# A change to a kernel

A Trainium2 kernel in Tile for eight cores. Each change is traced through the code before it is run; then its result is given, and at the end why.

## The reference

~~~python
import numpy as np
import jax
import jax.numpy as jnp
def _softmax(x, axis=-1):
    return jax.nn.softmax(x, axis=axis)
def _gelu(x):
    return jax.nn.gelu(x, approximate=True)
def _silu(x):
    return jax.nn.silu(x)
def _sigmoid(x):
    return jax.nn.sigmoid(x)
def _layernorm(x, axis=-1, eps=1e-05):
    m = jnp.mean(x, axis=axis, keepdims=True)
    v = jnp.var(x, axis=axis, keepdims=True)
    return (x - m) / jnp.sqrt(v + eps)
def _scatter_add(tgt, idx, src, axis=0):
    return tgt.at[idx].add(src)
def _segment_sum(src, seg, n):
    return jax.ops.segment_sum(src, seg, n)
kernel_name = 'mk_prb_d1_jaxref_r4_01d94d'
def setup_float32(seed: int=0):
    np.random.seed(seed)
    _w = jnp.asarray
    def _L0_attn_setup():
        import jax, jax.numpy as jnp
        import numpy as np
        B, N, E, H = (2, 512, 256, 8)
        HID = 256
        D = HID // H
        EPS = 1e-08
        def rms_norm(x, scale):
            rms = jnp.linalg.norm(x, axis=-1, keepdims=True) * x.shape[-1] ** (-0.5)
            return scale * (x / (rms + EPS))
        key = jax.random.key(0)
        ks = jax.random.split(key, 12)
        s = 0.02
        return {'x': jax.random.normal(ks[0], (B, N, E), jnp.float32), 'Wq': jax.random.normal(ks[1], (HID, E), jnp.float32) * s, 'bq': jnp.zeros((HID,), jnp.float32), 'Wk': jax.random.normal(ks[2], (HID, E), jnp.float32) * s, 'bk': jnp.zeros((HID,), jnp.float32), 'Wv': jax.random.normal(ks[3], (HID, E), jnp.float32) * s, 'bv': jnp.zeros((HID,), jnp.float32), 'Wu': jax.random.normal(ks[4], (HID, E), jnp.float32) * s, 'bu': jnp.zeros((HID,), jnp.float32), 'Wo': jax.random.normal(ks[5], (E, HID), jnp.float32) * s, 'bo': jnp.zeros((E,), jnp.float32), 'scale': jnp.ones((HID,), jnp.float32)}
    _L0_attn_in = _L0_attn_setup()
    def _L0_ffn_setup():
        import jax, jax.numpy as jnp
        import numpy as np
        B, T, D, E, H = (8, 512, 256, 8, 64)
        LN_EPS = 1e-05
        key = jax.random.key(0)
        ks = jax.random.split(key, 4)
        return {'x': jax.random.normal(ks[0], (B, T, D), dtype=jnp.float32), 'Wg': jax.random.normal(ks[1], (E, D), dtype=jnp.float32) * 0.02, 'ln_scale': jnp.ones((E, D), dtype=jnp.float32), 'ln_bias': jnp.zeros((E, D), dtype=jnp.float32), 'W1': jax.random.normal(ks[2], (E, D, H), dtype=jnp.float32) * 0.02, 'b1': jnp.zeros((E, H), dtype=jnp.float32), 'W2': jax.random.normal(ks[3], (E, H, D), dtype=jnp.float32) * 0.02, 'b2': jnp.zeros((E, D), dtype=jnp.float32)}
    _L0_ffn_in = _L0_ffn_setup()
    _d = {'L0_attn_x': _L0_attn_in['x'], 'L0_attn_Wq': _L0_attn_in['Wq'], 'L0_attn_bq': _L0_attn_in['bq'], 'L0_attn_Wk': _L0_attn_in['Wk'], 'L0_attn_bk': _L0_attn_in['bk'], 'L0_attn_Wv': _L0_attn_in['Wv'], 'L0_attn_bv': _L0_attn_in['bv'], 'L0_attn_Wu': _L0_attn_in['Wu'], 'L0_attn_bu': _L0_attn_in['bu'], 'L0_attn_Wo': _L0_attn_in['Wo'], 'L0_attn_bo': _L0_attn_in['bo'], 'L0_attn_scale': _L0_attn_in['scale'], 'L0_ffn_Wg': _L0_ffn_in['Wg'], 'L0_ffn_ln_scale': _L0_ffn_in['ln_scale'], 'L0_ffn_ln_bias': _L0_ffn_in['ln_bias'], 'L0_ffn_W1': _L0_ffn_in['W1'], 'L0_ffn_b1': _L0_ffn_in['b1'], 'L0_ffn_W2': _L0_ffn_in['W2'], 'L0_ffn_b2': _L0_ffn_in['b2']}
    _x0 = _d['L0_attn_x']
    _d['L0_attn_x'] = jax.random.normal(jax.random.fold_in(jax.random.key(0), 1), (2, 2048, 256), dtype=_x0.dtype)
    del _x0
    return _d
def reference_float32(L0_attn_x, L0_attn_Wq, L0_attn_bq, L0_attn_Wk, L0_attn_bk, L0_attn_Wv, L0_attn_bv, L0_attn_Wu, L0_attn_bu, L0_attn_Wo, L0_attn_bo, L0_attn_scale, L0_ffn_Wg, L0_ffn_ln_scale, L0_ffn_ln_bias, L0_ffn_W1, L0_ffn_b1, L0_ffn_W2, L0_ffn_b2):
    def _L0_attn_ref(x, Wq, bq, Wk, bk, Wv, bv, Wu, bu, Wo, bo, scale):
        import jax, jax.numpy as jnp
        import numpy as np
        B, N, E, H = (2, 512, 256, 8)
        HID = 256
        D = HID // H
        EPS = 1e-08
        def rms_norm(x, scale):
            rms = jnp.linalg.norm(x, axis=-1, keepdims=True) * x.shape[-1] ** (-0.5)
            return scale * (x / (rms + EPS))
        n = x.shape[-2]
        q = x @ Wq.T + bq
        u = x @ Wu.T + bu
        k = x @ Wk.T + bk
        v = x @ Wv.T + bv
        u = jax.nn.silu(u)
        v = jax.nn.silu(v)
        to_heads = lambda t: t.reshape(*t.shape[:-1], H, D).swapaxes(-3, -2)
        q, k, v = map(to_heads, (q, k, v))
        q = jax.nn.elu(q)
        k = jax.nn.elu(k)
        mask = jnp.tril(jnp.ones((n, n), q.dtype))
        energy = jnp.einsum('bhnd,bhmd->bhnm', q, k) * mask
        out = jnp.einsum('bhnm,bhmd->bhnd', energy, v)
        out = out.swapaxes(-3, -2).reshape(*x.shape[:-1], HID)
        out = rms_norm(out, scale)
        out = u * out
        return out @ Wo.T + bo
    def _L0_ffn_ref(x, Wg, ln_scale, ln_bias, W1, b1, W2, b2):
        import jax, jax.numpy as jnp
        import numpy as np
        B, T, D, E, H = (8, 512, 256, 8, 64)
        LN_EPS = 1e-05
        Bs, Ts, Ds = x.shape
        xt = x.reshape(Bs * Ts, Ds)
        logits = xt @ Wg.T
        top1 = jnp.argmax(logits, axis=-1)
        mu = jnp.mean(xt, axis=-1, keepdims=True)
        var = jnp.mean(jnp.square(xt - mu), axis=-1, keepdims=True)
        xhat = (xt - mu) * jax.lax.rsqrt(var + LN_EPS)
        n_experts = Wg.shape[0]
        def body(y, p):
            s_e, b_e, w1, bb1, w2, bb2, eid = p
            h = jax.nn.gelu((xhat * s_e + b_e) @ w1 + bb1, approximate=False)
            out = h @ w2 + bb2
            mask = (top1 == eid)[:, None].astype(out.dtype)
            return (y + mask * out, None)
        y0 = jnp.zeros_like(xt)
        y, _ = jax.lax.scan(body, y0, (ln_scale, ln_bias, W1, b1, W2, b2, jnp.arange(n_experts)))
        return y.reshape(Bs, Ts, Ds)
    x = L0_attn_x
    xn = _layernorm(x, axis=-1)
    x = x + _L0_attn_ref(xn, L0_attn_Wq, L0_attn_bq, L0_attn_Wk, L0_attn_bk, L0_attn_Wv, L0_attn_bv, L0_attn_Wu, L0_attn_bu, L0_attn_Wo, L0_attn_bo, L0_attn_scale) + _L0_ffn_ref(xn, L0_ffn_Wg, L0_ffn_ln_scale, L0_ffn_ln_bias, L0_ffn_W1, L0_ffn_b1, L0_ffn_W2, L0_ffn_b2)
    return x
_drawn_inputs = setup_float32
def setup_float32(seed=0):
    import zlib
    import numpy as np
    out = dict(_drawn_inputs(seed))
    spreads = {'L0_attn_bq': (0.0, 0.596),
     'L0_attn_bk': (0.0, 0.1),
     'L0_attn_bv': (0.0, 0.1),
     'L0_attn_bu': (0.0, 0.446),
     'L0_attn_bo': (0.0, 0.1),
     'L0_attn_scale': (1.0, 0.6),
     'L0_ffn_ln_scale': (1.0, 0.6),
     'L0_ffn_ln_bias': (0.0, 2.0),
     'L0_ffn_b1': (0.0, 0.8),
     'L0_ffn_b2': (0.0, 0.1)}
    factors = {}
    for name, (base, spread) in spreads.items():
        noise = np.random.default_rng([zlib.crc32(name.encode()), seed]).standard_normal(out[name].shape)
        drawn = base * np.exp(spread * noise) if base else spread * noise
        out[name] = jnp.asarray(drawn.astype(out[name].dtype))
    for name, factor in factors.items():
        out[name] = (out[name] * factor).astype(out[name].dtype)
    return out
def setup_inputs():
    return {k: jnp.asarray(v).astype(jnp.bfloat16) for k, v in setup_float32(0).items()}
def reference(**inputs):
    out = reference_float32(**{k: v.astype(jnp.float32) for k, v in inputs.items()})
    return jax.tree.map(lambda v: v.astype(jnp.bfloat16), out)
~~~

## The kernel

This version passes the check below. Lines that stand in the diff are not repeated here, as marked.

~~~python
import concourse.bass as bass
from concourse import mybir
from concourse.masks import make_identity
from concourse.replica_groups import get_cc_xor_peer_info
BF = mybir.dt.bfloat16
F32 = mybir.dt.float32
ENG = mybir.EngineType
ACT = mybir.ActivationFunctionType
OP = mybir.AluOpType
AX = mybir.AxisListType
PSUM = bass.MemoryType.PSUM
BIG = -1.0e30
def input_shard_spec():
    return {"L0_attn_x": ("core_a", ("core_b", "hbm"), None)}
def kernel(tc, ins, outs):
    nc = tc.nc
    out = outs[0]
# ... lines 18 to 91 stand in the diff
            xn = T("xn", [128, 4, 256])
            xT = T("xT", [128, 2, 512])
# ... lines 94 to 102 stand in the diff
                    for h in range(2):
                        nc.tensor.transpose(p[:, h, blk(a)], w[n][:, a, blk(h)], ident[:])
                return p
            def xtrans(src, pr):
                p = tpt([128, 2, 256])
                for i in range(2):
# ... lines 109 to 207 stand in the diff
                        p = get_cc_xor_peer_info(arm.logical, r ^ s)
                        cc.remote_dma(
# ... lines 210 to 225 stand in the diff
                            for j in range(4):
                                js = slice(32 * j, 32 * j + 32)
# ... lines 228 to 237 stand in the diff
                def attend(pr):
                    for i in range(2):
                        for g in range(2):
                            for j in range(4):
                                nc.tensor.matmul(
                                    po[pr][32 * j : 32 * j + 32, g, blk(i)],
# ... lines 244 to 278 stand in the diff
                for t in range(4):
                    nc.vector.scalar_tensor_tensor(lg[:, t], sw[:], mv[:, t, 0:1], pl[:, t], OP.mult, OP.add)
                mx = T("mx", [128, 4], F32)
                oh = T("oh", [128, 4, 8])
                bc = lambda a: a[:, :, None].to_broadcast([128, 4, 8])
                tie = T("tie", [128, 4, 8], F32)
                for e in range(8):
                    nc.gpsimd.memset(tie[:, :, e], float(8 - e))
                nc.vector.tensor_reduce(mx[:], lg[:], AX.X, OP.max)
                nc.vector.tensor_tensor(lg[:], lg[:], bc(mx), OP.is_equal)
# ... lines 289 to 362 stand in the diff
                def experts_out(pr):
                    p = mm([128, 2, 256])
                    for i in range(2):
                        t = 2 * pr + i
                        for m in range(4):
# ... lines 368 to 383 stand in the diff
                    for arm in tc.SwitchCoreId([ENG.Pool, ENG.SP], n=128):
                        r = arm.logical % 8
                        if r:
                            p = get_cc_xor_peer_info(arm.logical, r)
                            for t in ts:
                                cc.remote_dma(
                                    recv[:, t, r - 1, :], res[:, t], remote_sem=cc.sems[t],
                                    pid=p.peer_pid, routing_id=p.peer_routing_id, dma_engine_mask=p.peer_dma_mask,
                                )
                        else:
                            for t in ts:
                                cc.wait_inc(cc.sems[t], 3 * 16 + 4 * 8, acquire=[recv[:, t]])
                            for t in ts:
# ... lines 397 to 408 stand in the diff
~~~

## The check

Each version is built for the chip and then run in the instruction-level simulator with its race detector on. The run must end, and the outputs must be finite and agree with the reference within bounds. A version can fail by a data race, a semaphore race, a deadlock, NaN or inf, wrong values, a read of memory that it has not written, or a refusal by the build. The simulator fills memory that was never written with NaN and refuses most reads of bytes that still belong to an earlier tile. Tile gives a tile its slot at its first write; tiles of one tag take their slots in the order in which the code first writes them, while other ready work may be reordered; a deadlock over slots is found when the kernel is built.

## Change 1, to the kernel above

~~~diff
--- before.py
+++ after.py
@@ -18,74 +18,64 @@
     I = {k.replace("L0_", ""): v for k, v in ins.items()}
     with (
         tc.sbuf_pool(name="sb", bufs=1) as sb,
-        tc.tile_pool(name="tp", bufs=2, space=PSUM) as tp,
-        tc.tile_pool(name="mm", bufs=4, space=PSUM) as mmp,
+        nc.allow_low_precision(reason="sums of 3 or 4 terms, rounded once to bf16"),
+        tc.tile_pool(name="mm", bufs=6, space=PSUM) as mmp,
         tc.tile_pool(name="oo", bufs=1, space=PSUM) as oop,
     ):
         T = lambda name, shape, dt=BF: sb.tile(shape, dt, name=name)
         mm = lambda shape, dt=F32: mmp.tile(shape, dt, name="mm")
-        tpt = lambda shape, dt=BF: tp.tile(shape, dt, name="tp")
+        tpt = lambda shape: mm(shape, BF)
         blk = lambda i: slice(i * 128, (i + 1) * 128)
+        cols = lambda pr: slice(pr * 256, pr * 256 + 256)
+        pair = lambda pr: slice(2 * pr, 2 * pr + 2)
         xs = T("xs", [128, 4, 256])
         xv = I["attn_x"].rearrange("b (t p) d -> p (b t) d", p=128)
         nc.sync.dma_start(out=xs[:, 0:2], in_=xv[:, 0:2])
-        nc.scalar.dma_start(out=xs[:, 2:4], in_=xv[:, 2:4])
+        nc.sync.dma_start(out=xs[:, 2:4], in_=xv[:, 2:4])
         w = {}
-        for n, eng in (("Wk", nc.sync), ("Wv", nc.scalar), ("Wq", nc.sync), ("Wu", nc.sync), ("Wo", nc.sync)):
+        for n in ("Wk", "Wv", "Wq", "Wu"):
             w[n] = T("w_" + n, [128, 2, 256])
-            eng.dma_start(out=w[n][:], in_=I["attn_" + n].rearrange("(a p) e -> p a e", p=128))
+            nc.sync.dma_start(out=w[n][:], in_=I["attn_" + n].rearrange("(a p) e -> p a e", p=128))
         w1 = T("w1", [128, 2, 8, 64])
         for h in range(2):
             nc.sync.dma_start(out=w1[:, h], in_=I["ffn_W1"][:, blk(h), :].rearrange("e p c -> p e c"))
+        w["Wo"] = T("w_Wo", [128, 2, 256])
+        nc.sync.dma_start(out=w["Wo"][:], in_=I["attn_Wo"].rearrange("(a p) e -> p a e", p=128))
         w2 = T("w2", [128, 4, 256])
         nc.sync.dma_start(out=w2[:], in_=I["ffn_W2"].rearrange("e h d -> (e h) d").rearrange("(m p) d -> p m d", p=128))
         man = tc.manual_schedule(engines={ENG.PE, ENG.DVE, ENG.Activation, ENG.Pool})
-        col = tc.collective
-        sin = T("sin", [128, 3, 256])
+        sin = T("sin", [128, 3, 64])
         recv = T("recv", [128, 4, 7, 256])
         with man:
-            nc.gpsimd.memset(sin[:], 0.0)
             ones = T("ones", [128, 512])
             nc.vector.memset(ones[:], 1.0)
-            eps = T("eps", [128, 1], F32)
-            nc.vector.memset(eps[:], 1e-5)
-            half = T("half", [128, 4], F32)
+            half = T("half", [128, 2], F32)
             nc.vector.memset(half[:], 0.5)
+            nhalf = T("nhalf", [128, 4], F32)
+            nc.vector.memset(nhalf[:], -0.5)
+            bm = T("bm", [128, 256])
+            nc.vector.memset(bm[:], 0.0)
+            sm = T("sm", [128, 256])
+            nc.vector.memset(sm[:], 0.0)
+            b2 = T("b2", [128, 256])
+            nc.vector.memset(b2[:], 0.0)
+            nc.vector.memset(sin[:], 0.0)
+            ohT = T("ohT", [128, 512])
+            nc.vector.memset(ohT[:], 1.0)
+            mneg = T("mneg", [128, 8, 64])
+            nc.vector.memset(mneg[:], 0.0)
+            pre = T("pre", [128, 1], F32)
+            nc.scalar.activation(pre[:], ones[:, 0:1], ACT.Exp)
             ident = T("ident", [128, 128])
             make_identity(nc, ident[:])
-            sma = T("sma", [4, 256])
-            for row, n in enumerate(("attn_bk", "attn_bq", "attn_bu", "attn_scale")):
-                nc.gpsimd.dma_start(out=sma[row : row + 1, :], in_=I[n][None, :])
-            bv = T("bv", [1, 256])
-            nc.gpsimd.dma_start(out=bv[:], in_=I["attn_bv"][None, :])
-            smb = T("smb", [28, 256])
-            nc.gpsimd.dma_start(out=smb[0:8, :], in_=I["ffn_Wg"][:, :])
-            nc.gpsimd.dma_start(out=smb[8:16, :], in_=I["ffn_ln_scale"][:, :])
-            nc.gpsimd.dma_start(out=smb[16:24, :], in_=I["ffn_ln_bias"][:, :])
-            nc.gpsimd.dma_start(out=smb[24:28, 0:128], in_=I["ffn_b1"].rearrange("(m e) h -> m (e h)", m=4))
-            b2 = T("b2", [9, 256])
-            nc.gpsimd.dma_start(out=b2[0:8, :], in_=I["ffn_b2"][:, :])
-            nc.gpsimd.dma_start(out=b2[8:9, :], in_=I["attn_bo"][None, :])
-            bmask = T("bmask", [128, 128])
-            b4 = lambda a: a.rearrange("p (a b) -> p a b", b=32)
-            nc.gpsimd.affine_select(
-                out=b4(bmask[:]), in_=b4(ones[:, 0:128]),
-                pattern=[[-32, 4], [0, 32]], compare_op=OP.is_ge, fill=0.0, base=0, channel_multiplier=1,
-            )
-            nc.gpsimd.affine_select(
-                out=b4(bmask[:]), in_=b4(bmask[:]),
-                pattern=[[32, 4], [0, 32]], compare_op=OP.is_ge, fill=0.0, base=31, channel_multiplier=-1,
-            )
-            cmask = T("cmask", [128, 128])
-            def causal(dst, src, n):
-                nc.gpsimd.affine_select(
-                    out=dst, in_=src, pattern=[[0, n], [1, 128]] if n > 1 else [[1, 128]],
-                    compare_op=OP.is_ge, fill=0.0, base=0, channel_multiplier=-1,
-                )
-            causal(cmask[:], ones[:, 0:128], 1)
-            p = tpt([128, 512], F32)
-            for _ in range(5):
-                nc.tensor.matmul(p[:], lhsT=ones[:, 0:128], rhs=ones[:], start=True, stop=True)
+            for row, n in enumerate(("attn_bk", "attn_bq", "attn_bu", "attn_bv")):
+                nc.gpsimd.dma_start(out=bm[row : row + 1, :], in_=I[n][None, :])
+            po = [oop.tile([128, 2, 256], F32, name=f"o{pr}") for pr in range(2)]
+            def warm(k, n=512):
+                for _ in range(k):
+                    nc.tensor.matmul(
+                        po[1][:].rearrange("p a b -> p (a b)")[:, 0:n], lhsT=ones[:, 0:128], rhs=ones[:, 0:n], start=True, stop=True
+                    )
             st = T("st", [128, 4, 6], F32)
             mv = T("mv", [128, 4, 2], F32)
             rstd = T("rstd", [128, 4], F32)
@@ -94,9 +84,6 @@
             xnT = T("xnT", [128, 2, 512])
             xhT = T("xhT", [128, 2, 512])
             wT = {n: T("wT_" + n, [128, 2, 256]) for n in ("Wk", "Wv", "Wq", "Wu", "Wo")}
-            def stats(t):
-                nc.vector.bn_stats(out=st[:, t], in_=xs[:, t])
-                nc.vector.bn_aggr(out=mv[:, t], in_=st[:, t])
             def wtrans(n):
                 p = tpt([128, 2, 256])
                 for a in range(2):
@@ -109,99 +96,137 @@
                     for h in range(2):
                         nc.tensor.transpose(p[:, h, blk(i)], src[:, 2 * pr + i, blk(h)], ident[:])
                 return p
-            half_cols = lambda pr: slice(pr * 256, pr * 256 + 256)
-            pair = lambda pr: slice(2 * pr, 2 * pr + 2)
-            for t in range(4):
-                stats(t)
-                if t % 2:
-                    pr = t // 2
-                    nc.scalar.activation(rstd[:, pair(pr)], mv[:, pair(pr), 1], ACT.Sqrt, bias=eps[:])
-                    p = xtrans(xs, pr)
-                    nc.scalar.copy(xT[:, :, half_cols(pr)], p[:])
-            for pr in range(2):
-                nc.vector.reciprocal(rstd[:, pair(pr)], rstd[:, pair(pr)])
-                for t in range(2 * pr, 2 * pr + 2):
+            def stats(pr):
+                for t in (2 * pr, 2 * pr + 1):
+                    nc.vector.bn_stats(out=st[:, t], in_=xs[:, t])
+                for t in (2 * pr, 2 * pr + 1):
+                    nc.vector.bn_aggr(out=mv[:, t], in_=st[:, t])
+                nc.gpsimd.tensor_scalar(rstd[:, pair(pr)], mv[:, pair(pr), 1], 1e-5, None, OP.add)
+                nc.gpsimd.tensor_tensor(rstd[:, pair(pr)], rstd[:, pair(pr)], nhalf[:, 0:2], OP.pow)
+            def normal(pr):
+                for t in (2 * pr, 2 * pr + 1):
                     nc.vector.tensor_scalar(xn[:, t], xs[:, t], mv[:, t, 0:1], rstd[:, t : t + 1], OP.subtract, OP.mult)
+            warm(4)
+            px = [xtrans(xs, 0)]
+            warm(1)
+            px.append(xtrans(xs, 1))
+            warm(1)
+            stats(0)
+            stats(1)
+            pk_ = wtrans("Wk")
+            nc.scalar.copy(xT[:, :, cols(0)], px[0][:])
+            nc.scalar.copy(wT["Wk"][:], pk_[:])
+            pv_ = wtrans("Wv")
+            warm(1)
+            normal(0)
+            p0 = xtrans(xn, 0)
+            nc.scalar.copy(wT["Wv"][:], pv_[:])
+            nc.scalar.copy(xnT[:, :, cols(0)], p0[:])
+            pq_ = wtrans("Wq")
+            warm(1)
+            normal(1)
+            p1 = xtrans(xn, 1)
+            nc.vector.tensor_copy(xnT[:, :, cols(1)], p1[:])
+            nc.scalar.copy(wT["Wq"][:], pq_[:])
+            for row, n, k in ((0, "attn_scale", 1), (8, "ffn_Wg", 8), (16, "ffn_ln_scale", 8), (24, "ffn_ln_bias", 8)):
+                nc.gpsimd.dma_start(out=sm[row : row + k, :], in_=I[n][None, :] if k == 1 else I[n][:, :])
+            nc.gpsimd.dma_start(out=sm[32:36, 0:128], in_=I["ffn_b1"].rearrange("(m e) h -> m (e h)", m=4))
+            nc.gpsimd.dma_start(out=b2[0:8, :], in_=I["ffn_b2"][:, :])
+            nc.gpsimd.dma_start(out=b2[8:9, :], in_=I["attn_bo"][None, :])
+            cmask = T("cmask", [128, 128])
+            def causal(dst, src, n):
+                nc.gpsimd.affine_select(
+                    out=dst, in_=src, pattern=[[0, n], [1, 128]] if n > 1 else [[1, 128]],
+                    compare_op=OP.is_ge, fill=0.0, base=0, channel_multiplier=-1,
+                )
+            causal(cmask[:], ones[:, 0:128], 1)
             rstd2 = T("rstd2", [128, 4], F32)
             nmr2 = T("nmr2", [128, 4], F32)
             nc.gpsimd.tensor_tensor(rstd2[:], rstd[:], rstd[:], OP.mult)
             nc.gpsimd.tensor_tensor(rstd2[:], rstd2[:], mv[:, :, 1], OP.mult)
-            pk_ = wtrans("Wk")
-            nc.scalar.copy(wT["Wk"][:], pk_[:])
-            pv_ = wtrans("Wv")
-            nc.scalar.copy(wT["Wv"][:], pv_[:])
-            nc.scalar.activation(rstd2[:], rstd2[:], ACT.Sqrt, bias=eps[:])
-            for pr in range(2):
-                p = xtrans(xn, pr)
-                nc.vector.tensor_copy(xnT[:, :, half_cols(pr)], p[:])
-            smT = T("smT", [128, 2, 4], F32)
-            p = tpt([128, 2, 4])
-            for h in range(2):
-                nc.tensor.transpose(p[:, h], sma[:, blk(h)], ident[0:4, 0:4])
-            nc.vector.tensor_copy(smT[:], p[:])
-            bk_, bq_, bu_, sc_ = ([smT[:, g, c : c + 1] for g in range(2)] for c in range(4))
-            pq_ = wtrans("Wq")
-            nc.scalar.copy(wT["Wq"][:], pq_[:])
+            nc.gpsimd.tensor_scalar(rstd2[:], rstd2[:], 1e-5, None, OP.add)
+            nc.gpsimd.tensor_tensor(rstd2[:], rstd2[:], nhalf[:], OP.pow)
+            nc.gpsimd.tensor_tensor(rstd2[:], rstd2[:], rstd[:], OP.mult)
+            xh = T("xh", [128, 4, 256])
+            for t in range(4):
+                nc.gpsimd.tensor_scalar(xh[:, t], xs[:, t], mv[:, t, 0:1], rstd2[:, t : t + 1], OP.subtract, OP.mult)
+            nc.gpsimd.affine_select(
+                out=mneg[:], in_=mneg[:], pattern=[[1, 8], [0, 64]], compare_op=OP.is_equal, fill=BIG, base=0,
+                channel_multiplier=-1,
+            )
             kT = T("kT", [128, 2, 512])
             qT = T("qT", [128, 2, 512])
-            def project(n, g):
-                p = mm([128, 512])
-                for h in range(2):
-                    nc.tensor.matmul(p[:], lhsT=wT[n][:, h, blk(g)], rhs=xnT[:, h], start=h == 0, stop=h == 1)
+            uT = T("uT", [128, 2, 512])
+            v = T("v", [128, 4, 256])
+            kk = T("kk", [128, 4, 256])
+            def project(n, pr, row):
+                p = mm([128, 2, 256])
+                for g in range(2):
+                    nc.tensor.matmul(p[:, g], lhsT=bm[:, blk(g)], rhs=ident[:, row : row + 1].to_broadcast([128, 256]), start=True, stop=False)
+                    for h in range(2):
+                        nc.tensor.matmul(p[:, g], lhsT=wT[n][:, h, blk(g)], rhs=xnT[:, h, cols(pr)], start=False, stop=h == 1)
                 return p
-            def elu1(n, bias, g, eng):
-                p = project(n, g)
-                e = sb.tile([128, 512], F32, name=f"elu_{n}{g}")
-                nc.scalar.activation(e[:], p[:], ACT.Exp, bias=bias[g])
-                eng.tensor_scalar(e[:], e[:], 1.0, -1.0, OP.min, OP.add)
-                return p, e
-            def elu2(pe, bias, dst, g):
-                nc.vector.scalar_tensor_tensor(dst[:, g], pe[0][:], bias[g], pe[1][:], OP.add, OP.max)
-            v = T("v", [128, 4, 256])
-            th = T("th", [128, 4, 256])
-            kk = T("kk", [128, 4, 256])
+            def eexp(p, name):
+                e = sb.tile([128, 2, 256], F32, name=name)
+                nc.scalar.activation(e[:], p[:], ACT.Exp)
+                return e
+            def elu(p, e, dst, pr):
+                nc.vector.tensor_scalar(e[:], e[:], 1.0, -1.0, OP.min, OP.add)
+                nc.vector.tensor_tensor(dst[:, :, cols(pr)], e[:], p[:], OP.max)
             def vproj(pr):
                 p = mm([128, 2, 256])
                 for i in range(2):
-                    for h in range(2):
-                        nc.tensor.matmul(p[:, i], lhsT=xnT[:, h, blk(2 * pr + i)], rhs=wT["Wv"][:, h], start=h == 0, stop=False)
-                    nc.tensor.matmul(p[:, i], lhsT=ones[0:1, 0:128], rhs=bv[:], start=False, stop=True)
-                nc.scalar.activation(th[:, pair(pr)], p[:], ACT.Tanh, scale=0.5)
+                    nc.tensor.matmul(p[:, i], lhsT=ident[:, 3:4].to_broadcast([128, 128]), rhs=bm[:], start=True, stop=False)
+                    for h in range(2):
+                        nc.tensor.matmul(p[:, i], lhsT=xnT[:, h, blk(2 * pr + i)], rhs=wT["Wv"][:, h], start=False, stop=h == 1)
                 return p
-            def silu2(p, pr):
-                nc.vector.scalar_tensor_tensor(v[:, pair(pr)], th[:, pair(pr)], 1.0, p[:], OP.add, OP.mult)
+            def tanh(p, name):
+                th = T(name, [128, 2, 256])
+                nc.scalar.activation(th[:], p[:], ACT.Tanh, scale=0.5)
+                return th
+            def silu2(dst, p, th):
+                nc.vector.scalar_tensor_tensor(dst, th[:], 1.0, p[:], OP.add, OP.mult)
             def ktrans(pr):
                 p = tpt([128, 2, 256])
                 for i in range(2):
                     for g in range(2):
                         nc.tensor.transpose(p[:, i, blk(g)], kT[:, g, blk(2 * pr + i)], ident[:])
                 nc.scalar.copy(kk[:, pair(pr)], p[:])
-            for g in range(2):
-                elu2(elu1("Wk", bk_, g, nc.vector), bk_, kT, g)
-            pv = [vproj(pr) for pr in range(2)]
-            for pr in range(2):
-                silu2(pv[pr], pr)
+            pk0 = project("Wk", 0, 0)
+            ek0 = eexp(pk0, "ek0")
+            pk1 = project("Wk", 1, 0)
+            ek1 = eexp(pk1, "ek1")
+            elu(pk0, ek0, kT, 0)
+            pv0 = vproj(0)
+            tv0 = tanh(pv0, "tv0")
+            elu(pk1, ek1, kT, 1)
+            pv1 = vproj(1)
+            tv1 = tanh(pv1, "tv1")
+            silu2(v[:, pair(0)], pv0, tv0)
+            pq0 = project("Wq", 0, 1)
+            ktrans(0)
+            eq0 = eexp(pq0, "eq0")
+            silu2(v[:, pair(1)], pv1, tv1)
+            pq1 = project("Wq", 1, 1)
+            ktrans(1)
+            eq1 = eexp(pq1, "eq1")
             pu_ = wtrans("Wu")
-            qe = [elu1("Wq", bq_, g, nc.gpsimd) for g in range(2)]
-            for pr in range(2):
-                ktrans(pr)
-            S = T("S", [128, 256])
-            L = T("L", [128, 4, 256])
-            def state(n, po):
-                for g in range(2):
-                    for t in range(n):
-                        nc.tensor.matmul(po[:, blk(g)], lhsT=kk[:, t, blk(g)], rhs=v[:, t, blk(g)], start=t == 0, stop=t == n - 1)
-            def mask_state(dst, po, n):
-                nc.vector.tensor_tensor(
-                    dst.rearrange("p (n c) -> p n c", n=n), po.rearrange("p (n c) -> p n c", n=n),
-                    bmask[:, None, :].to_broadcast([128, n, 128]), OP.mult,
-                )
-            with col(replica_groups=[list(range(8))], shared_outs=[sin[:], recv[:]], sems=5) as cc:
-                pS = mm([128, 256])
-                state(4, pS[:])
-                mask_state(S[:], pS[:], 2)
-                for g in range(2):
-                    elu2(qe[g], bq_, qT, g)
+            nc.scalar.copy(wT["Wu"][:], pu_[:])
+            nc.scalar.copy(xT[:, :, cols(1)], px[1][:])
+            elu(pq0, eq0, qT, 0)
+            S = T("S", [128, 64])
+            P = T("P", [128, 3, 2, 32])
+            with tc.collective(replica_groups=[list(range(8))], shared_outs=[sin[:], recv[:]], sems=5) as cc:
+                ps = mm([128, 4, 2, 32])
+                for t in range(4):
+                    for g in range(2):
+                        for j in range(4):
+                            c = slice(g * 128 + 32 * j, g * 128 + 32 * j + 32)
+                            nc.tensor.matmul(
+                                ps[32 * j : 32 * j + 32, t, g], lhsT=kk[:, t, c], rhs=v[:, t, c],
+                                start=t == 0 and g == 0, stop=t == 3 and g == 1,
+                            )
+                nc.vector.tensor_reduce(S[:], ps[:].rearrange("p t g c -> p (g c) t"), AX.X, OP.add)
                 for arm in tc.SwitchCoreId([ENG.Pool], n=128):
                     r = arm.logical % 8
                     for s in range(r + 1, (r // 4) * 4 + 4):
@@ -210,16 +235,10 @@
                             sin[:, r % 4, :], S[:], remote_sem=cc.sems[4],
                             pid=p.peer_pid, routing_id=p.peer_routing_id, dma_engine_mask=p.peer_dma_mask,
                         )
-                    if r % 4:
-                        cc.wait_inc(cc.sems[4], 16 * (r % 4), acquire=[sin[:]])
-                nc.scalar.copy(wT["Wu"][:], pu_[:])
-                pL = mm([128, 2, 256])
-                for n in (1, 2):
-                    state(n, pL[:, n - 1])
-                mask_state(L[:, 1:3].rearrange("p n c -> p (n c)"), pL[:].rearrange("p n c -> p (n c)"), 4)
+                nc.vector.tensor_copy(P[:], ps[:, 0:3])
+                elu(pq1, eq1, qT, 1)
                 em = T("em", [128, 2, 4, 4, 128])
-                po = [oop.tile([128, 2, 256], F32, name=f"o{pr}") for pr in range(2)]
-                def energies(pr):
+                def energies(pr, nact):
                     ps = [mm([128, 2, 2, 128]) for _ in range(4)]
                     for i in range(2):
                         for g in range(2):
@@ -228,10 +247,10 @@
                                 ts = blk(2 * pr + i)
                                 nc.tensor.matmul(ps[j][:, i, g], lhsT=kT[js, g, ts], rhs=qT[js, g, ts], start=True, stop=True)
                     f = lambda j: ps[j][:].rearrange("p i g n -> p (i g) n")
-                    for j in (2, 3):
+                    for j in range(4 - nact, 4):
                         nc.scalar.copy(em[:, pr, j], f(j))
                         causal(em[:, pr, j], em[:, pr, j], 4)
-                    for j in (0, 1):
+                    for j in range(4 - nact):
                         nc.vector.tensor_tensor(
                             em[:, pr, j], f(j), cmask[:, None, :].to_broadcast([128, 4, 128]), OP.mult
                         )
@@ -244,35 +263,38 @@
                                     lhsT=v[:, 2 * pr + i, g * 128 + 32 * j : g * 128 + 32 * j + 32],
                                     rhs=em[:, pr, j, 2 * i + g], start=i == 0 and g == 0, stop=False,
                                 )
-                    for i in range(2):
-                        t = 2 * pr + i
-                        if t:
-                            for g in range(2):
-                                nc.tensor.matmul(
-                                    po[pr][:, g, blk(i)], lhsT=L[:, t, blk(g)], rhs=qT[:, g, blk(t)], start=False, stop=False
-                                )
-                energies(0)
-                pL3 = mm([128, 256])
-                state(3, pL3[:])
-                mask_state(L[:, 3], pL3[:], 2)
-                uT = T("uT", [128, 2, 512])
-                for g in range(2):
-                    p = project("Wu", g)
-                    nc.scalar.activation(uT[:, g], p[:], ACT.Silu, bias=bu_[g])
-                smbT = T("smbT", [128, 2, 24])
+                def states(pr, st, n0, stop):
+                    for g in range(2):
+                        for j in range(4):
+                            js = slice(32 * j, 32 * j + 32)
+                            nc.tensor.matmul(
+                                po[pr][js, g, 128 * n0 : 256], lhsT=st(js, g), rhs=qT[js, g, pr * 256 + 128 * n0 : pr * 256 + 256],
+                                start=False, stop=stop and g == 1,
+                            )
+                local = lambda t: (lambda js, g: P[js, t, g])
+                pu0 = project("Wu", 0, 2)
+                tu0 = tanh(pu0, "tu0")
+                energies(0, 2)
+                smT = T("smT", [128, 2, 36])
+                scl = T("scl", [128, 2], F32)
                 b1T = T("b1T", [128, 4], F32)
-                p = tpt([128, 2, 28])
+                pm = tpt([128, 2, 128])
                 for h in range(2):
-                    r = 28 if h == 0 else 24
-                    nc.tensor.transpose(p[:, h, 0:r], smb[0:r, blk(h)], ident[0:r, 0:r])
-                nc.vector.tensor_copy(smbT[:], p[:, :, 0:24])
-                nc.vector.tensor_copy(b1T[:], p[:, 0, 24:28])
+                    nc.tensor.transpose(pm[:, h], sm[:, blk(h)], ident[:])
+                nc.vector.tensor_copy(smT[:], pm[:, :, 0:36])
+                nc.vector.tensor_copy(b1T[:], pm[:, 0, 32:36])
+                nc.vector.tensor_copy(scl[:], pm[:, :, 0])
+                silu2(uT[:, :, cols(0)], pu0, tu0)
                 pl = mm([128, 5, 8])
                 for h in range(2):
-                    nc.tensor.matmul(pl[:, 4], lhsT=ones[:, 0:128], rhs=smbT[:, h, 0:8], start=h == 0, stop=h == 1)
+                    nc.tensor.matmul(pl[:, 4], lhsT=ones[:, 0:128], rhs=smT[:, h, 8:16], start=h == 0, stop=h == 1)
                 for t in range(4):
                     for h in range(2):
-                        nc.tensor.matmul(pl[:, t], lhsT=xT[:, h, blk(t)], rhs=smbT[:, h, 0:8], start=h == 0, stop=h == 1)
+                        nc.tensor.matmul(pl[:, t], lhsT=xT[:, h, blk(t)], rhs=smT[:, h, 8:16], start=h == 0, stop=h == 1)
+                attend(0)
+                states(0, local(0), 1, False)
+                pu1 = project("Wu", 1, 2)
+                tu1 = tanh(pu1, "tu1")
                 sw = T("sw", [128, 8], F32)
                 nc.vector.tensor_scalar(sw[:], pl[:, 4], -1.0, None, OP.mult)
                 lg = T("lg", [128, 4, 8], F32)
@@ -289,74 +311,64 @@
                 nc.vector.tensor_tensor(lg[:], lg[:], tie[:], OP.mult)
                 nc.vector.tensor_reduce(mx[:], lg[:], AX.X, OP.max)
                 nc.vector.tensor_tensor(oh[:], lg[:], bc(mx), OP.is_equal)
-                attend(0)
-                energies(1)
-                ohT = T("ohT", [9, 512])
-                nc.gpsimd.memset(ohT[:], 1.0)
-                mneg = T("mneg", [8, 8, 64])
-                nc.gpsimd.memset(mneg[:], 0.0)
-                nc.gpsimd.affine_select(
-                    out=mneg[:], in_=mneg[:], pattern=[[1, 8], [0, 64]], compare_op=OP.is_equal, fill=BIG, base=0,
-                    channel_multiplier=-1,
-                )
-                nc.vector.reciprocal(rstd2[:], rstd2[:])
-                nc.vector.tensor_tensor(rstd2[:], rstd2[:], rstd[:], OP.mult)
-                nc.vector.scalar_tensor_tensor(nmr2[:], mv[:, :, 0], -1.0, rstd2[:], OP.mult, OP.mult)
-                xh = T("xh", [128, 4, 256])
+                energies(1, 2)
+                silu2(uT[:, :, cols(1)], pu1, tu1)
                 w1s = T("w1s", [128, 2, 8, 64])
-                for t in range(4):
-                    nc.gpsimd.tensor_scalar(xh[:, t], xs[:, t], rstd2[:, t : t + 1], nmr2[:, t : t + 1], OP.mult, OP.add)
                 for h in range(2):
-                    nc.gpsimd.tensor_tensor(w1s[:, h], w1[:, h], smbT[:, h, 8:16, None].to_broadcast([128, 8, 64]), OP.mult)
+                    nc.gpsimd.tensor_tensor(w1s[:, h], w1[:, h], smT[:, h, 16:24, None].to_broadcast([128, 8, 64]), OP.mult)
                 for pr in range(2):
                     p = xtrans(xh, pr)
-                    nc.scalar.copy(xhT[:, :, half_cols(pr)], p[:])
-                attend(1)
+                    nc.scalar.copy(xhT[:, :, cols(pr)], p[:])
                 p = tpt([8, 512])
                 for t in range(4):
                     nc.tensor.transpose(p[:, blk(t)], oh[:, t], ident[:])
                 nc.vector.tensor_copy(ohT[0:8], p[:])
+                attend(1)
+                states(1, local(0), 0, False)
+                states(1, local(1), 0, False)
+                states(1, local(2), 1, False)
                 pb = mm([128, 4])
                 for e in range(8):
                     for h in range(2):
                         nc.tensor.matmul(
                             pb[64 * (e % 2) : 64 * (e % 2) + 64, e // 2 : e // 2 + 1],
-                            lhsT=w1[:, h, e], rhs=smbT[:, h, 16 + e : 17 + e], start=h == 0, stop=h == 1,
+                            lhsT=w1[:, h, e], rhs=smT[:, h, 24 + e : 25 + e], start=h == 0, stop=h == 1,
                         )
                 b1e = T("b1e", [128, 4], F32)
                 nc.vector.tensor_tensor(b1e[:], pb[:], b1T[:], OP.add)
-                pw = wtrans("Wo")
-                for g in range(2):
-                    nc.vector.tensor_scalar(wT["Wo"][:, g], pw[:, g], sc_[g], None, OP.mult)
-                sp = T("sp", [128, 256])
-                nc.vector.tensor_tensor(sp[:], sin[:, 0], sin[:, 1], OP.add)
-                nc.vector.tensor_tensor(sp[:], sp[:], sin[:, 2], OP.add)
                 hT = T("hT", [128, 4, 512])
                 for m in range(4):
                     p = mm([128, 512])
                     for h in range(2):
                         nc.tensor.matmul(p[:], lhsT=w1s[:, h, 2 * m : 2 * m + 2], rhs=xhT[:, h], start=h == 0, stop=False)
-                    nc.tensor.matmul(p[:], lhsT=mneg[:, 2 * m : 2 * m + 2], rhs=ohT[0:8], start=False, stop=True)
+                    nc.tensor.matmul(p[:], lhsT=mneg[:, 2 * m : 2 * m + 2], rhs=ohT[:], start=False, stop=True)
                     nc.scalar.activation(hT[:, m], p[:], ACT.Gelu, bias=b1e[:, m : m + 1])
+                pw = wtrans("Wo")
+                for g in range(2):
+                    nc.vector.tensor_scalar(wT["Wo"][:, g], pw[:, g], scl[:, g : g + 1], 0.5, OP.mult, OP.mult)
+                for arm in tc.SwitchCoreId([ENG.Pool], n=128):
+                    r = arm.logical % 8
+                    if r % 4:
+                        cc.wait_inc(cc.sems[4], 16 * (r % 4), acquire=[sin[:]])
+                sp = T("sp", [128, 2, 32])
+                nc.vector.tensor_reduce(sp[:].rearrange("p g c -> p (g c)"), sin[:].rearrange("p r c -> p c r"), AX.X, OP.add)
                 sq = T("sq", [128, 2, 2, 256])
                 uo = T("uo", [128, 2, 2, 256])
                 rr = [T(f"rr{pr}", [128, 2], F32) for pr in range(2)]
-                rs = T("rs", [128, 4, 256], F32)
                 res = T("res", [128, 4, 256])
+                mean = T("mean", [128, 1])
+                nc.gpsimd.memset(mean[:], 1.0 / 256.0)
                 def earlier(pr):
-                    for g in range(2):
-                        nc.tensor.matmul(
-                            po[pr][:, g], lhsT=sp[:, blk(g)], rhs=qT[:, g, half_cols(pr)], start=False, stop=g == 1
-                        )
+                    states(pr, lambda js, g: sp[js, g], 0, True)
                     nc.scalar.activation(sq[:, pr], po[pr][:], ACT.Square)
-                    nc.vector.tensor_tensor(uo[:, pr], po[pr][:], uT[:, :, half_cols(pr)], OP.mult)
+                    nc.vector.tensor_tensor(uo[:, pr], po[pr][:], uT[:, :, cols(pr)], OP.mult)
                 def rms(pr):
                     p = mm([128, 2])
                     for i in range(2):
                         for g in range(2):
-                            nc.tensor.matmul(p[:, i : i + 1], lhsT=sq[:, pr, g, blk(i)], rhs=ones[:, 0:1], start=g == 0, stop=g == 1)
+                            nc.tensor.matmul(p[:, i : i + 1], lhsT=sq[:, pr, g, blk(i)], rhs=mean[:], start=g == 0, stop=g == 1)
                     r = rr[pr]
-                    nc.vector.tensor_scalar(r[:], p[:], 1.0 / 256.0, None, OP.mult)
+                    nc.vector.tensor_copy(r[:], p[:])
                     nc.gpsimd.tensor_tensor(r[:], r[:], half[:, 0:2], OP.pow)
                     nc.vector.tensor_scalar(r[:], r[:], 2e-8, None, OP.add)
                     nc.vector.reciprocal(r[:], r[:])
@@ -368,16 +380,18 @@
                             nc.tensor.matmul(p[:, i], lhsT=hT[:, m, blk(t)], rhs=w2[:, m], start=m == 0, stop=False)
                         nc.tensor.matmul(p[:, i], lhsT=ohT[:, blk(t)], rhs=b2[:], start=False, stop=False)
                         nc.tensor.matmul(p[:, i], lhsT=ident[:], rhs=xs[:, t], start=False, stop=True)
-                    nc.scalar.copy(rs[:, pair(pr)], p[:])
-                def final(pr):
+                    return p
+                def final(pr, rs):
                     p = mm([128, 2, 256])
+                    y = T(f"y{pr}", [128, 2, 256], F32)
                     for i in range(2):
                         t = 2 * pr + i
                         for g in range(2):
                             nc.tensor.matmul(p[:, i], lhsT=uo[:, pr, g, blk(i)], rhs=wT["Wo"][:, g], start=g == 0, stop=g == 1)
                     for i in range(2):
                         t = 2 * pr + i
-                        nc.vector.scalar_tensor_tensor(res[:, t], p[:, i], rr[pr][:, i : i + 1], rs[:, t], OP.mult, OP.add)
+                        nc.scalar.mul(y[:, i], p[:, i], rr[pr][:, i : i + 1])
+                        nc.vector.tensor_tensor(res[:, t], rs[:, i], y[:, i], OP.add)
                 o = out.rearrange("b (c t p) d -> p t (b c) d", p=128, t=4)
                 def gather(pr):
                     ts = range(2 * pr, 2 * pr + 2)
@@ -397,12 +411,12 @@
                                 nc.sync.dma_start(out=o[:, t, 0, :], in_=res[:, t])
                                 nc.sync.dma_start(out=o[:, t, 1:8, :], in_=recv[:, t])
                 earlier(0)
+                earlier(1)
                 rms(0)
-                earlier(1)
+                rs0 = experts_out(0)
+                final(0, rs0)
+                gather(0)
                 rms(1)
-                experts_out(0)
-                final(0)
-                gather(0)
-                experts_out(1)
-                final(1)
+                rs1 = experts_out(1)
+                final(1, rs1)
                 gather(1)
~~~

### Trace

1. Hunks in diff order.
 - Pools: `tp` goes, `mm` has 6 bufs, and `tpt` draws from `mm`. Input DMAs all move to `nc.sync`.
 - Setup: `sin` shrinks to [128,3,64]. `bm`, `sm`, `b2`, `ohT` and `mneg` become 128-partition tiles. `eps` and `bmask` go. `po` is made early and `warm` writes `po[1]`.
 - Statistics: rstd comes from Pool `pow` instead of Sqrt.
 - Projections: biases enter by a matmul against `bm`. `project` works per token pair.
 - State: `ps` [128,4,2,32], `S` [128,64] and `P` [128,3,2,32]. The send stays in place and the wait moves later.
 - Attention: `states` with 32x32 blocks replaces the `L` matmuls.
 - Small parameters: `sm`, transposed into `smT`, `scl` and `b1T`.
 - Experts: the mask matmul reads all of `ohT`, and `mneg` is built early, its select on Pool.
 - Tail: the residual stays in PSUM as `rs0`, `rs1`; `y{pr}` is added; `earlier(1)` precedes `rms(0)`.

2. PSUM space. `mm` holds 6 one-bank slots, and `o0` and `o1` are [128,2,256] F32, 2 KiB each. 6 + 2 = 8 banks, which is exactly what exists.

3. Can the six slots deadlock? Counting tiles whose last reader stands later in the code: after the `xtrans` calls, `px[0]`, `px[1]` and `pk_` make 3. Around `ktrans(1)`: `px[1]`, `pq0`, `pq1` and its own tile, 4. At `pu_`: 4 again. At `energies(0, 2)`: `pu0` plus four `ps`, 5. At `energies(1, 2)`: `pl` was read by the `lg` lines, so `pu1` plus four, 5. In the tail: `rs0` and the `final` tile, 2. The count never passes 5, and every release precedes the first write that needs its slot.

4. Bias matmuls. `lhsT=bm[:, blk(g)]` against `ident[:, row : row + 1].to_broadcast([128, 256])` gives sum_k bm[k,m]·ident[k,row] = bm[row,m]. Rows are bk 0, bq 1, bu 2, bv 3, and the calls pass 0, 1, 2 and column 3 for v. The rows of `bm` above 3 are zero from the memset and also meet zeros of `ident`. Each `start=True` clears bits, not data, per the Trainium skill's PSUM page, so group g=0 survives the start of g=1 in the same bank.

5. Scaling. `elu` computes max(min(exp,1)-1, x), the right function, with one PSUM input. `silu2` yields 2·silu(x). For v the factor cancels in the norm, with `2e-8` in place of 1e-8. For u the factor 0.5 on `wT["Wo"]` removes it. `mean` is 1/256, exact in bf16. These agree with the reference.

6. State matmuls. `start=t == 0 and g == 0` comes once per quadrant j, first in that quadrant. The other (t,g) columns then find clear bits and overwrite. `P` copies t = 0..2. `S` reduces over t with (g c) of 64, matching `sin[:, r % 4, :]`.

7. `states` puts row tile j and column tile j into `po[pr][js]`. Is that a bank conflict? The four j matmuls use different row tiles and one bank, and the Trainium skill's PSUM page carries the vendor's warning against different row tiles in one bank at once. Its measured error for two row tiles is in one bank × quadrant, and here j=0..3 write quadrants 0..3; g=1 returns to quadrant j with the same row tile j. The printed lines do not settle which granularity applies, so a conflict remains possible, not certain.

8. Coverage of earlier chunks. `states(0, local(0), 1, False)` adds chunk 0 to token tile 1. For pr=1, locals 0 and 1 go to both tiles and local 2 to the last only. That is causal. `earlier` adds `sp` to all four tiles.

9. Semaphore move. Core r sends to r+1 up to the end of its group of four, each send adding 16 to `cc.sems[4]`. The wait is `16 * (r % 4)` with `acquire=[sin[:]]`: for r=3, 48 from three senders, the full count. Every Pool send precedes every Pool wait in program order, so the chain has no cycle. `sp` is read by DVE after the acquire. For r%4 = 0 the memset zeros are read.

10. `sm` rows: scale 0, Wg 8:16, ln_scale 16:24, ln_bias 24:32, b1 32:36. Reads `smT[:, h, 8:16]`, `16:24`, `24 + e : 25 + e`, `pm[:, 0, 32:36]` and `pm[:, :, 0]` match those rows, and the remaining rows are zeros from the memset.

11. Padded contractions: are rows beyond the real ones neutral? For `ohT` with `b2`: `ohT` is 1.0 in rows 8..127, `b2` holds bo in row 8 and zeros in 9..127, so the product is right.

12. The same question for `mneg`. It is now [128,8,64], zeroed, then `affine_select` runs over all partitions with `pattern=[[1, 8], [0, 64]]`, `channel_multiplier=-1`, `OP.is_equal`, `fill=BIG`. The expression is e - p: zero keeps 0.0, anything else becomes -1e30.
 - p=0: e=0 keeps 0, the others BIG. p=7: e=7 keeps 0.
 - p=8: e runs 0..7, e - 8 is never 0, so the whole row is BIG. p=127: likewise.
 Rows 8..127, 120 of them, are entirely BIG.

13. The consumer is `nc.tensor.matmul(p[:], lhsT=mneg[:, 2 * m : 2 * m + 2], rhs=ohT[:], start=False, stop=True)`. The old form used `ohT[0:8]` and an 8-row `mneg`. The only later write to `ohT` is `nc.vector.tensor_copy(ohT[0:8], p[:])`, so rows 8..127 stay 1.0.
 For a token with top expert 3, the column for e=3 gets 0 from rows 0..7 and 120·(-1e30) = -1.2e32 from the rest. The column for e=2 gets one more BIG. Every expert is therefore masked, the chosen one included, for m = 0..3.

14. Consequence. -1.2e32 is finite in fp32. `ACT.Gelu` of it gives zero, as it already did for the -1e30 of unchosen experts. So `hT` is zero everywhere and `experts_out` contributes only b2, bo and x. The h @ W2 term is lost. Size: pre-activation spread is near 1.1, gelu rms near 0.75, times sqrt(64)·0.02 gives about 0.12 per output element, against outputs of spread about 1. That far exceeds bf16 rounding, and it hits every token.

15. Remaining tail. `final` has ACT `mul` write `y` from PSUM and DVE add `rs` (PSUM) to `y` (SBUF): one PSUM input, legal. `res` is written before each gather. `warm` on `po[1]` is later overwritten by `attend(1)` with a start in each quadrant. No new fault.

16. Weighing. The fault of steps 12 and 13 is certain on every schedule and yields finite wrong numbers. The row-tile concern of step 7 would be met earlier, but the writes fall in distinct quadrants, so it ranks below. Forecast: the kernel builds, runs to the end, and disagrees with the reference because padding `mneg` to 128 rows masks every expert.

Verdict before the run: it gives wrong values (chance of passing: 4 in 100).

### Result

The version gave wrong values.

~~~text
AssertionError: relative error 1.143064e-01 > 2e-2
assert 0.11430639918641036 < 0.02
~~~

## Trying a fix

Steps 12 to 14 found this fault: the message's relative error 0.1143 against 2e-2 fits their lost expert term, about 0.12 per element against outputs of spread about 1. Confining the select to `mneg[0:8]` leaves rows 8..127 at zero and keeps the 128-row contraction.

~~~diff
--- before.py
+++ after.py
@@ -152,5 +152,5 @@
                 nc.gpsimd.tensor_scalar(xh[:, t], xs[:, t], mv[:, t, 0:1], rstd2[:, t : t + 1], OP.subtract, OP.mult)
             nc.gpsimd.affine_select(
-                out=mneg[:], in_=mneg[:], pattern=[[1, 8], [0, 64]], compare_op=OP.is_equal, fill=BIG, base=0,
+                out=mneg[0:8], in_=mneg[0:8], pattern=[[1, 8], [0, 64]], compare_op=OP.is_equal, fill=BIG, base=0,
                 channel_multiplier=-1,
             )
~~~

Rows 8..127 of `mneg` keep their memset zeros, so the ones of `ohT` there add nothing; rows 0..7 give 0 for the chosen expert and -1e30 for the other seven. No tile, slot or semaphore is added. The measured error matches the lost term, so a second fault hidden beneath it would have to be small beside 0.114. The remaining risk is bf16 rounding in the new state and residual paths. Chance of passing: 95 in 100.

The patched version passed the check.

The run confirms the repair: the select confined to `mneg[0:8]` brings the result within bounds, and nothing that the bound can see was hidden beneath the lost expert term. It does not settle step 7's question about row tiles, and the patched version was not run on a chip. The patch cures the fault and gives up no part of the change: the 128-row contraction stays. Contracting over rows 0..7 alone, `mneg[0:8]` against `ohT[0:8]`, would also be right, but would take the padding of this product back.

## Why change 1 failed

The rule is the arithmetic of the contraction: in every padded row the two factors must multiply to zero. A select with a fill counts as a write to those rows, so zeroing the tile beforehand is not enough.

Before the change the same select and fill were harmless, because `mneg` had eight rows and the product read only `ohT[0:8]`. A chip would compute the same masked sums and be harmed (not run).

The trace in hindsight. The forecast was right. Steps 12 and 13 decided it, and step 14's estimate of 0.12 is borne out by the result.

Step 1 is false in "Input DMAs all move to `nc.sync`": the biases, `attn_scale`, `ffn_Wg`, the norm parameters, `ffn_b1`, `ffn_b2` and `attn_bo` stay on `nc.gpsimd`.

Step 9 is false in "every Pool wait": `cc.wait_inc` itself executes nothing here; it makes later accesses of `sin` wait. Its "`sp` is read by DVE after the acquire" should name `sin`; that instruction writes `sp`.

Step 7's doubt stays open for a chip. The simulator did not report it, and the patched version passes with the same `states`. The slot count of step 3 agrees with a build that found no deadlock.

To carry over. When a change pads a contraction to 128 partitions, evaluate both operands on every padded row, including what a later select with a fill writes there; one factor must be zero and the other finite.
